# Attention residual moved from a Vector-engine add to accumulating DMAs: ScalarE copies output rows out of PSUM, and Pool adds input rows and then bias rows to x1 in DRAM

A Trainium2 kernel in raw Bass, reviewed for correctness before it was run.

## The reference

~~~python
import numpy as np
import jax
import jax.numpy as jnp
def _softmax(x, axis=-1):
    return jax.nn.softmax(x, axis=axis)
def _gelu(x):
    return jax.nn.gelu(x, approximate=True)
def _silu(x):
    return jax.nn.silu(x)
def _sigmoid(x):
    return jax.nn.sigmoid(x)
def _layernorm(x, axis=-1, eps=1e-05):
    m = jnp.mean(x, axis=axis, keepdims=True)
    v = jnp.var(x, axis=axis, keepdims=True)
    return (x - m) / jnp.sqrt(v + eps)
def _scatter_add(tgt, idx, src, axis=0):
    return tgt.at[idx].add(src)
def _segment_sum(src, seg, n):
    return jax.ops.segment_sum(src, seg, n)
kernel_name = 'mk_xattn_ffn_d1_seqx_r2_a729a8'
def setup_inputs(seed: int=0):
    np.random.seed(seed)
    _w = jnp.asarray
    def _rec_inputs():
        import jax
        import jax.numpy as jnp
        _rk = jax.random.key(seed)
        x = 7.22e-05 + 1 * jax.random.normal(jax.random.fold_in(_rk, 1), (8, 1024, 512), jnp.float32)
        _lenS = 1024 - jax.random.randint(jax.random.fold_in(_rk, 7), (8,), 0, max(1, 1024 // 4) + 1, jnp.int32)
        _lenS2 = 64 - jax.random.randint(jax.random.fold_in(_rk, 8), (8,), 0, max(1, 64 // 4) + 1, jnp.int32)
        _ctx_768P = jax.random.normal(jax.random.fold_in(_rk, 11), (8, 16, 384), jnp.float32)
        _ctx_768c = jax.random.dirichlet(jax.random.fold_in(_rk, 511), 0.3 * jnp.ones((16,), jnp.float32), (8, 64))
        _ctx_768t = jnp.einsum('bsk,bkd->bsd', _ctx_768c, _ctx_768P)
        _ctx_768t = _ctx_768t * jax.lax.rsqrt(jnp.mean(jnp.square(_ctx_768t)) + 1e-12) * 0.953939
        ctx_768 = -0.000191848 + 0.999787 * (_ctx_768t + 0.3 * jax.random.normal(jax.random.fold_in(_rk, 611), (8, 64, 384), jnp.float32))
        return (x, ctx_768)
    x, ctx_768 = _rec_inputs()
    def _L0_xattn_setup():
        import jax, jax.numpy as jnp
        import numpy as np
        NUM_HEADS = 16
        CLAMP = 10000.0
        key = jax.random.key(seed)
        ks = jax.random.split(key, 8)
        B, Nq, Nkv, Cq, Ckv = (4, 1024, 1024, 512, 384)
        s_q = 1.0 / np.sqrt(Cq)
        s_kv = 1.0 / np.sqrt(Ckv)
        return {'query': jax.random.normal(ks[0], (B, Nq, Cq), jnp.float32), 'key_value': jax.random.normal(ks[1], (B, Nkv, Ckv), jnp.float32), 'Wq': jax.random.normal(ks[2], (Cq, Cq), jnp.float32) * s_q, 'bq': jnp.zeros((Cq,), jnp.float32), 'Wk': jax.random.normal(ks[3], (Ckv, Cq), jnp.float32) * s_kv, 'bk': jnp.zeros((Cq,), jnp.float32), 'Wv': jax.random.normal(ks[4], (Ckv, Cq), jnp.float32) * s_kv, 'bv': jnp.zeros((Cq,), jnp.float32), 'Wo': jax.random.normal(ks[5], (Cq, Cq), jnp.float32) * s_q, 'bo': jnp.zeros((Cq,), jnp.float32)}
    _L0_xattn_all = _L0_xattn_setup()
    _L0_xattn_in = {k: v for k, v in _L0_xattn_all.items() if k in ('Wq', 'bq', 'Wk', 'bk', 'Wv', 'bv', 'Wo', 'bo')}
    del _L0_xattn_all
    def _L0_ffn_setup():
        import jax, jax.numpy as jnp
        import numpy as np
        B, S, D_MODEL, D_FF = (4, 1024, 512, 2048)
        def _quantum_transform(hidden, theta, w_real, w_imag):
            imag = w_imag * jnp.sin(theta + hidden * 0.1)
            quantum_phase = jnp.cos(theta) * w_real + jnp.sin(theta) * w_imag
            return hidden + quantum_phase * imag * 0.1
        key = jax.random.key(seed)
        ks = jax.random.split(key, 8)
        return {'x': jax.random.normal(ks[0], (B, S, D_MODEL), dtype=jnp.float32), 'W1': jax.random.normal(ks[1], (D_MODEL, D_FF), dtype=jnp.float32) * (1.0 / np.sqrt(D_MODEL)), 'b1': jnp.zeros((D_FF,), dtype=jnp.float32), 'quantum_phases': jax.random.normal(ks[2], (D_FF,), dtype=jnp.float32) * (2.0 * np.pi), 'quantum_weights_real': jax.random.normal(ks[3], (D_FF,), dtype=jnp.float32) * 0.1, 'quantum_weights_imag': jax.random.normal(ks[4], (D_FF,), dtype=jnp.float32) * 0.1, 'W2': jax.random.normal(ks[5], (D_FF, D_MODEL), dtype=jnp.float32) * (1.0 / np.sqrt(D_FF)), 'b2': jnp.zeros((D_MODEL,), dtype=jnp.float32)}
    _L0_ffn_all = _L0_ffn_setup()
    _L0_ffn_in = {k: v for k, v in _L0_ffn_all.items() if k in ('W1', 'b1', 'quantum_phases', 'quantum_weights_real', 'quantum_weights_imag', 'W2', 'b2')}
    del _L0_ffn_all
    return {'x': x, 'ctx_768': ctx_768, 'L0_xattn_Wq': _L0_xattn_in['Wq'], 'L0_xattn_bq': _L0_xattn_in['bq'], 'L0_xattn_Wk': _L0_xattn_in['Wk'], 'L0_xattn_bk': _L0_xattn_in['bk'], 'L0_xattn_Wv': _L0_xattn_in['Wv'], 'L0_xattn_bv': _L0_xattn_in['bv'], 'L0_xattn_Wo': _L0_xattn_in['Wo'], 'L0_xattn_bo': _L0_xattn_in['bo'], 'L0_ffn_W1': _L0_ffn_in['W1'], 'L0_ffn_b1': _L0_ffn_in['b1'], 'L0_ffn_quantum_phases': _L0_ffn_in['quantum_phases'], 'L0_ffn_quantum_weights_real': _L0_ffn_in['quantum_weights_real'], 'L0_ffn_quantum_weights_imag': _L0_ffn_in['quantum_weights_imag'], 'L0_ffn_W2': _L0_ffn_in['W2'], 'L0_ffn_b2': _L0_ffn_in['b2']}
def reference(x, ctx_768, L0_xattn_Wq, L0_xattn_bq, L0_xattn_Wk, L0_xattn_bk, L0_xattn_Wv, L0_xattn_bv, L0_xattn_Wo, L0_xattn_bo, L0_ffn_W1, L0_ffn_b1, L0_ffn_quantum_phases, L0_ffn_quantum_weights_real, L0_ffn_quantum_weights_imag, L0_ffn_W2, L0_ffn_b2):
    import jax
    import jax.numpy as jnp
    def _L0_xattn_ref(query, key_value, Wq, bq, Wk, bk, Wv, bv, Wo, bo):
        import jax, jax.numpy as jnp
        import numpy as np
        NUM_HEADS = 16
        CLAMP = 10000.0
        B, Nq, Cq = query.shape
        Nkv = key_value.shape[1]
        H = NUM_HEADS
        D = Cq // H
        scale = D ** (-0.5)
        q = (query @ Wq + bq).reshape(B, Nq, H, D).transpose(0, 2, 1, 3)
        k = (key_value @ Wk + bk).reshape(B, Nkv, H, D).transpose(0, 2, 1, 3)
        v = (key_value @ Wv + bv).reshape(B, Nkv, H, D).transpose(0, 2, 1, 3)
        attn = jnp.einsum('bhqd,bhkd->bhqk', q, k) * scale
        attn = jnp.clip(attn, -CLAMP, CLAMP)
        attn = jax.nn.softmax(attn, axis=-1)
        attn = jnp.where(jnp.any(jnp.isnan(attn)), jnp.asarray(1.0 / Nkv, attn.dtype), attn)
        x = jnp.einsum('bhqk,bhkd->bqhd', attn, v).reshape(B, Nq, Cq)
        return x @ Wo + bo
    def _L0_ffn_ref(x, W1, b1, quantum_phases, quantum_weights_real, quantum_weights_imag, W2, b2):
        import jax, jax.numpy as jnp
        import numpy as np
        B, S, D_MODEL, D_FF = (4, 1024, 512, 2048)
        def _quantum_transform(hidden, theta, w_real, w_imag):
            imag = w_imag * jnp.sin(theta + hidden * 0.1)
            quantum_phase = jnp.cos(theta) * w_real + jnp.sin(theta) * w_imag
            return hidden + quantum_phase * imag * 0.1
        hidden = jnp.einsum('bsd,df->bsf', x, W1) + b1
        q = _quantum_transform(hidden, quantum_phases, quantum_weights_real, quantum_weights_imag)
        act = jax.nn.relu(q)
        return jnp.einsum('bsf,fd->bsd', act, W2) + b2
    x = x + _L0_xattn_ref(_layernorm(x, axis=-1), ctx_768, L0_xattn_Wq, L0_xattn_bq, L0_xattn_Wk, L0_xattn_bk, L0_xattn_Wv, L0_xattn_bv, L0_xattn_Wo, L0_xattn_bo)
    x = x + _L0_ffn_ref(_layernorm(x, axis=-1), L0_ffn_W1, L0_ffn_b1, L0_ffn_quantum_phases, L0_ffn_quantum_weights_real, L0_ffn_quantum_weights_imag, L0_ffn_W2, L0_ffn_b2)
    return x
_drawn_inputs = setup_inputs
def setup_inputs(seed=0):
    import zlib
    import numpy as np
    out = dict(_drawn_inputs(seed))
    spreads = {'L0_xattn_bq': (0.0, 0.385),
     'L0_xattn_bk': (0.0, 2.0),
     'L0_xattn_bv': (0.0, 0.1),
     'L0_xattn_bo': (0.0, 0.1),
     'L0_ffn_b1': (0.0, 0.1),
     'L0_ffn_b2': (0.0, 0.1)}
    factors = {'L0_ffn_quantum_phases': 8.0,
     'L0_ffn_quantum_weights_real': 42.361,
     'L0_ffn_quantum_weights_imag': 8.0}
    for name, (base, spread) in spreads.items():
        noise = np.random.default_rng([zlib.crc32(name.encode()), seed]).standard_normal(out[name].shape)
        drawn = base * np.exp(spread * noise) if base else spread * noise
        out[name] = jnp.asarray(drawn.astype(out[name].dtype))
    for name, factor in factors.items():
        out[name] = (out[name] * factor).astype(out[name].dtype)
    return out
~~~

## The kernel before

This version passed the check below.

Parts that the change does not touch are left out, as marked.

~~~python
from contextlib import ExitStack
import math
import numpy as np
import concourse.bass as bass
from concourse import mybir
F32 = mybir.dt.float32
F32R = mybir.dt.float32r
I32 = mybir.dt.int32
ALU = mybir.AluOpType
ACT = mybir.ActivationFunctionType
AX_X = mybir.AxisListType.X
P = 128
BANKS, BANK = 8, 512
B, N, C = 8, 1024, 512
HEADS, KEYS, CK = 16, 64, 384
FF = 2048
D = C // HEADS
SCALE = float(D) ** -0.5
CLAMP = 10000.0
EPS = 1e-5
TOK = 512
TILES = B * N // TOK
TPB = N // TOK
NB = TOK // P
KC = C // P
KK = CK // P
HG = P // D
GROUPS = TILES * KC
GB = TPB * KC
SG = HG * KEYS
PAIRS = HG // 2
FC = FF // P
HALF1 = FC // 2
FP = FC // 2
FFN_PAIRS = TILES // 2
PLAIN = 2
STEPS_F = (FFN_PAIRS - 1) * FP
PRODUCTS = ("P1", "P6", "P4", "P2", "P5", "P7", "P3")
NP = len(PRODUCTS)
OPERANDS = ("B11", "B21", "T1", "T2", "T4", "T3", "B22")
MOVING = {"P1": "B11", "P2": "B21", "P3": "B22", "P4": "T4", "P5": "T1", "P6": "T2", "P7": "T3"}
BANK_OF = {"P1": 0, "P2": 0, "P6": 1, "P7": 1, "P5": 2, "P3": 2, "P4": 3}
OPENS = ("P1", "P6", "P5", "P4")
OPERAND_SUMS = ("T1", "T2", "T4", "T3")
# ... lines 45 to 47 left out
ROUND = 1.5 * 2.0 ** 23
TWO_PI = 2.0 * math.pi
SIN_SCALE = 6.283185
PI_DOWN = 3.1415925
PI_A = 6.28125
PI_B = float(np.float32(np.round((TWO_PI - PI_A) * 2.0 ** 20) / 2.0 ** 20))
PI_C = TWO_PI - PI_A - PI_B
LAG_A = 2
LAG_B = 3
SCORE_BUFS = 3
STAGE = 2
LATE_STAGE = STAGE + NB
ACTS = LAG_B + 1
XBUFS = 2
O_BUFS = 7
STEPS_A = GROUPS + LAG_A + NB
SWEPT = FC - 2
XT_AT = (1, 2, 6, 8, 9, 10, 11)
FIRST_XT_AT = (24, 25, 29, 30, 31)
FIRST_SUMS_AT = (28, 29, 30, 31)
T_SUMS_AT = (4, 5, 7, 8)
SUMS_AT, SUMS_EACH = 2, 3
GUARDED = TILES - 2
CONSTS = 5
WARM = 30, 2
PAR_REDUCED = 19
S_BANKS = NB * SG // BANK
TURNED = 2
# ... lines 76 to 89 left out
LAST_Y_BANKS = (5, 4, 7, 6, 5, 4)
XT0_BANKS = (3, 4, 6, 7)
K_BANKS, K_STEPS = (2, 3, 7, 5), (None, None, None, 1)
V_BANKS, V_STEPS = (2, 6, 2, 6), (0, 0, 1, 3)
K_SPLIT_STEPS = (None, None, 0, 1)
V_SPLIT_STEPS, V_LO_STEPS = (0, 1, 2, 5), (1, 2, 4, 6)
WO_STEPS = (3, 4, 5, 5)
WO_BY_POOL = (1, 3)
WARM_BANK = 1
# ... lines 99 to 107 left out
def xattn_ffn(nc, x, ctxt, wq, bq, wk, bk, wv, bv, wo, bo, w1, b1, phases, w_real, w_imag,
# ... lines 109 to 113 left out
    with stack:
        def sem(name):
            return stack.enter_context(nc.semaphore(name))
        def sems(name, n):
            return [sem(f"{name}{i}") for i in range(n)]
        def sbuf(where, name, shape, dt=F32):
            return where.enter_context(nc.sbuf_tensor(name, shape, dt))
# ... lines 121 to 213 left out
        psum = stack.enter_context(nc.psum_tensor("psum", [P, BANKS, BANK], F32))
# ... lines 215 to 223 left out
        kt_psum, kt_hi_done, kt_lo_done = sem("kt_psum"), sem("kt_hi_done"), sem("kt_lo_done")
        kt_stored = sems("kt_stored", KC)
        quarters_in, kbd_in = sems("quarters_in", KC), sems("kbd_in", PAIRS)
        kbd_first = w2_in = quarters_in
        vn_psum, vn_done, vn_hi_done, vn_lo_done = (sem(n) for n in ("vn_psum", "vn_done", "vn_hi_done", "vn_lo_done"))
        vn_stored = sem("vn_stored")
        vbd_in = sems("vbd_in", PAIRS)
        bq_scaled = par_sin = sem("bq_scaled")
        mean_step, mean_moved = sem("mean_step"), sem("mean_moved")
        par_step = sem("par_step")
        x_in = sems("x_in", XBUFS)
        first_in = sems("first_in", NB)
        res_in, x1_stored = sems("res_in", NB), sems("x1_stored", NB)
        out_stored, last_stored = sems("out_stored", XBUFS), sem("last_stored")
        weights_in = sems("weights_in", W1_SLOTS)
        wq_in, wo_in, w1_in = weights_in[:KC], weights_in[KC:], weights_in
        stage_in = sems("stage_in", STAGE) + kt_stored
        w_hi_done, w_lo_done = sem("w_hi_done"), sem("w_lo_done")
        stats_done, eps_done, rstd_done, xn_done = (sem(n) for n in ("stats_done", "eps_done", "rstd_done", "xn_done"))
        stats_raw, shift_rows_done = sem("stats_raw"), sem("shift_rows_done")
        q_full_done, halves_done = sem("q_full_done"), sem("halves_done")
        xt_psum, xt_hi_done, xt_lo_done = sem("xt_psum"), sem("xt_hi_done"), sem("xt_lo_done")
        q_psum, q_hi_done, q_lo_done = sem("q_psum"), sem("q_hi_done"), sem("q_lo_done")
        s_psum, clip_done, square_done = sem("s_psum"), sem("clip_done"), sem("square_done")
        top_done, shift_done, exp_done = sem("top_done"), sem("shift_done"), sem("exp_done")
# ... lines 249 to 272 left out
        FFN_CHUNKS = len(ffn_chunks)
# ... lines 274 to 310 left out
        def scaled_tile(i):
            T = i // KC + 2
            return 1 if i == 1 else T if i % KC == KC - 1 and T < TILES else None
        def half_rows(part):
            return slice(part * NB // 2, (part + 1) * NB // 2)
        def biased_tile(i):
            t, late = divmod(i - LAG_A - 2 * KC - 1, KC)
            return t if t >= 0 and not late else None
# ... lines 319 to 322 left out
        SQ = 32
# ... lines 324 to 340 left out
        TURNED_TILES = TILES - TURNED
# ... lines 342 to 348 left out
        PLACE = {"B11": raw_operand("B11"), "B21": raw_operand("B21"), "B12": raw_operand("B12"),
# ... lines 350 to 407 left out
        def _(sp):
            def load_chunk(n):
                if STAGE <= n < HALF1 + STAGE:
                    sp.wait_ge(w_lo_done, SPLIT0 + n - STAGE + 1)
                elif n >= HALF1 + LATE_STAGE:
                    sp.wait_ge(w_lo_done, SPLIT0 + n - LATE_STAGE + 1)
                sp.dma_start(as_chunk(n, stage_row(n)), chunk_source(n)).then_inc(stage_in[stage_slot(n)], 16)
            def load_x(t):
                if t >= XBUFS:
                    sp.wait_ge(xt_lo_done, KC * (t - XBUFS + 1))
                sp.dma_start(x_sb[t % XBUFS][:], x_rows[t]).then_inc(x_in[t % XBUFS], 16)
            def carry_out(T, half):
                sp.wait_ge(a_turned, 2 * (T - TURNED) + half + 1)
# ... lines 421 to 465 left out
            def store_part(half, n):
                sp.wait_ge(w_lo_done, w1_split[FC - 1 if half else HALF1 - 1])
                w1_half = (w1b if half else w1a)[:].rearrange("p (g f) s k m -> p g f s (k m)", f=2)
                name, part = W1_PARTS[n // 2], n % 2
# ... lines 470 to 473 left out
            for blk in range(NB):
                sp.dma_start(x_sb[0][:, blk, :], x_rows[0][:, blk, :]).then_inc(first_in[blk], 16)
            sp.dma_start(ctxt_sb[:], ctxt.rearrange("(k p) n -> p k n", p=P)).then_inc(ctx_in, 16)
            sp.dma_start(wk_sb[:], wk.rearrange("(k p) c -> p k c", p=P)).then_inc(kw_in, 16)
# ... lines 478 to 481 left out
            for k in range(KC):
                sp.dma_start(res[:, k, :], wo[k * P:(k + 1) * P, :]).then_inc(wo_in[k], 16)
            place_first_keys(0)
            load_x(1)
# ... lines 486 to 494 left out
            place_first_keys(3)
            store_keys(3)
            store_values(1)
            for n in range(STAGE):
                load_chunk(n)
            sp.dma_start(bo_row[:], bo.partition_broadcast(P)).then_inc(bo_in, 16)
            load_x(3)
            store_values(2)
            carry_out(TURNED, 0)
            carry_out(TURNED, 1)
            carry_back(TURNED)
            store_values(3)
            sp.wait_ge(w_lo_done, 2 * KC)
            for blk in range(NB):
                sp.dma_start(res[:, blk, :], x_rows[0][:, blk, :]).then_inc(res_in[blk], 16)
            for n in range(TILES * NB):
                t, blk = divmod(n, NB)
                b, T = n // GB + 1, n // NB + 3
                if blk == 1 and t + 4 < TILES:
                    load_x(t + 4)
                if blk == NB - 2 and T < TILES:
                    carry_out(T, 0)
                if blk == NB - 1 and T < TILES:
                    carry_back(T)
                if b < B:
                    if n % GB == 0:
                        place_keys(b, 0)
                    if n % GB == 2:
                        place_keys(b, 1)
                    if n % GB == 3:
                        place_values(b, 0)
                    if n % GB == 5:
                        place_values(b, 1)
                if blk == NB - 2 and T < TILES:
                    carry_out(T, 1)
                sp.wait_ge(y_done, n + 1)
                sp.dma_start(x1_rows[t][:, blk, :], res[:, blk, :]).then_inc(x1_stored[blk], 16)
                if 0 < n < TILES * NB - NB + 1:
                    t1, blk1 = divmod(n + NB - 1, NB)
                    sp.wait_ge(x1_stored[blk1], 16 * t1)
                    sp.dma_start(res[:, blk1, :], x_rows[t1][:, blk1, :]).then_inc(res_in[blk1], 16)
                if blk == NB - 1 and t < HALF1:
                    load_chunk(STAGE + t)
                if blk == NB - 1 and HALF1 <= t < HALF1 + 2 * len(W1_PARTS):
                    store_part(0, t - HALF1)
                if n == NB * GUARDED + 1:
                    sp.wait_ge(guard_done, 1)
                    sp.wait_ge(x1_biased, 16 * 2)
                    sp.wait_ge(xt_lo_done, KC * TILES)
                    for blk1 in range(NB):
                        sp.dma_start(x_sb[0][:, blk1, :], x1_rows[0][:, blk1, :]).then_inc(first_in[blk1], 16)
                    sp.dma_start(x_sb[1][:], x1_rows[1]).then_inc(x_in[1], 16)
            def rows_out(T, half):
                w = turned_at(T)
# ... lines 549 to 581 left out
            def store_w2(c):
                sp.wait_ge(w_lo_done, w2_split[c])
                sp.dma_start(w2s[c], w2_ring[:, c % W2_SLOTS].bitcast(F32).rearrange("p s x -> p (s x)"))\
                    .then_inc(w2_stored[c % W2_SLOTS], 16)
# ... lines 586 to 591 left out
            def load_rows(T):
# ... lines 593 to 600 left out
                sp.wait_ge(x1_biased, 16 * (T + 1))
                sp.dma_start(x_sb[T % 2][:], x1_rows[T]).then_inc(x_in[T % 2], 16)
            def load_acc(T):
                if T >= 2:
                    sp.wait_ge(out_stored[T % 2], 16 * (T // 2))
                elif T == 1:
                    sp.wait_ge(w_lo_done, SPLIT0 + FFN_CHUNKS)
                sp.wait_ge(x1_biased, 16 * (T + 1))
                sp.dma_start(acc[:, T % 2], x1_rows[T]).then_inc(acc_in[T % 2], 16)
            def store_acc(T):
                sp.wait_ge(y2_done, NB * (T + 1))
# ... lines 612 to 614 left out
            for blk in range(NB):
                sp.wait_ge(x1_stored[blk], 16 * TILES)
            for n in later_chunks(1):
                load_chunk(n)
# ... lines 619 to 699 left out
        def _(pool):
# ... lines 701 to 714 left out
                if T >= 2:
                    pool.wait_ge(xn_done, T - 1)
                pool.tensor_tensor(rstd[:, T % 2, :], var_eps[:, T % 2, :], minus_half[:], ALU.pow)\
                    .then_inc(rstd_done, 1)
            def values_to_lo(n):
                pool.wait_ge(vn_hi_done, n + 1)
                pool.tensor_tensor(v_parts[:, :, 1, :], by_pair(v_sb[:, n, :]), v_parts[:, :, 0, :].bitcast(F32), ALU.subtract)\
                    .then_inc(vn_lo_done, 1)
            def q_to_lo(i):
                pool.wait_ge(q_hi_done, i + 1)
                pool.tensor_tensor(q_lo[:, i % 2, :], q_full[:], q_hi[:, i % 2, :].bitcast(F32), ALU.subtract)\
                    .then_inc(q_lo_done, 1)
            def add_bias_rows(t):
                for blk in range(NB):
                    pool.wait_ge(x1_stored[blk], 16 * (t + 1))
                if t:
                    pool.wait_ge(x1_biased, 16 * t)
                pool.dma_start(x1_rows[t], bo_row[:].unsqueeze(1).to_broadcast([P, NB, C]), accum_op=ALU.add)\
                    .then_inc(x1_biased, 16)
            rsqrt(0)
            def reduce_phase(dst, src, tmp, part, done):
                pool.tensor_scalar(tmp, src, 1.0 / TWO_PI, ROUND, ALU.mult, ALU.add).then_inc(par_step, 1)
                pool.wait_ge(par_step, done + 1)
                pool.tensor_scalar(tmp, tmp, ROUND, None, ALU.subtract).then_inc(par_step, 1)
                pool.wait_ge(par_step, done + 2)
                for n, two_pi_part in enumerate((PI_A, PI_B, PI_C)):
                    pool.tensor_scalar(part, tmp, -two_pi_part, None, ALU.mult).then_inc(par_step, 1)
                    pool.wait_ge(par_step, done + 3 + 2 * n)
                    pool.tensor_tensor(dst, dst if n else src, part, ALU.add).then_inc(par_step, 1)
                    pool.wait_ge(par_step, done + 4 + 2 * n)
            pool.wait_ge(par_in, 64)
            reduce_phase(red[:, 1, :], par[:, 0, :], red[:, 0, :], red[:, 5, :], 0)
            pool.tensor_scalar(red[:, 2, :], red[:, 1, :], math.pi / 2, None, ALU.add).then_inc(par_step, 1)
            pool.wait_ge(par_step, 9)
            reduce_phase(red[:, 7, :], red[:, 2, :], red[:, 0, :], red[:, 5, :], 9)
            pool.tensor_scalar(red[:, 3, :], red[:, 1, :], PI_DOWN, -PI_DOWN, ALU.min, ALU.max).then_inc(par_step, 1)
            pool.tensor_scalar(red[:, 4, :], red[:, 7, :], PI_DOWN, -PI_DOWN, ALU.min, ALU.max).then_inc(par_step, 1)
            pool.wait_ge(par_step, PAR_REDUCED)
            pool.tensor_scalar(red[:, 6, :], par[:, 3, :], 0.1, None, ALU.mult).then_inc(par_step, 1)
            pool.wait_ge(par_step, PAR_REDUCED + 1)
            pool.tensor_tensor(red[:, 2, :], red[:, 6, :], red[:, 1, :], ALU.add).then_inc(par_step, 1)
            pool.wait_ge(par_step, PAR_REDUCED + 2)
            pool.tensor_scalar(u_shift[:], red[:, 2, :], 1.0 / TWO_PI, None, ALU.mult).then_inc(par_step, 1)
            pool.tensor_scalar(p_shift[:], red[:, 1, :], 1.0 / TWO_PI, None, ALU.mult).then_inc(par_step, 1)
            def scale_rows(i):
                if i:
# ... lines 761 to 764 left out
            for i in range(GROUPS + 1):
# ... lines 766 to 780 left out
                    rows = prob[:, i % SCORE_BUFS]
                    pool.tensor_tensor(rows, rows, top[:, i % 2, :].unsqueeze(2).to_broadcast([P, NB * HG, KEYS]),
                                       ALU.subtract).then_inc(shift_done, 1)
                if i + 1 < GROUPS and i not in (KC, KC + 1):
                    q_to_lo(i + 1)
                if scales_last(i):
                    scale_rows(i)
                if has_burst(i):
                    rsqrt(scaled_tile(i + 1))
                if biased_tile(i) == 0:
                    pool.wait_ge(bo_in, 16)
                if biased_tile(i) is not None:
                    add_bias_rows(biased_tile(i))
                for k in WO_BY_POOL:
                    if WO_STEPS[k] == i:
                        pool.wait_ge(w_hi_done, KC + k + 1)
                        pool.tensor_tensor(wo_lo[:, k, :], res[:, k, :], wo_hi[:, k, :].bitcast(F32), ALU.subtract)\
                            .then_inc(w_lo_done, 1)
            pool.wait_ge(nan_count, 4)
            count = pool.alloc_register("rows_without_nan")
            pool.reg_load(count, ok_count[0:1, 0:1])
            fixed = [0, 0, 0]
            def loaded(tile, rows):
                pool.dma_start(tile, rows).then_inc(fix_in, 16)
                fixed[0] += 1
# ... lines 806 to 838 left out
            def fold(tile, room, width, adds, moves):
                while width > 1:
# ... lines 841 to 843 left out
                    pool.wait_ge(mean_moved, 16 * moves)
                    pool.tensor_tensor(tile[0:width], tile[0:width], room[0:width], ALU.add).then_inc(mean_step, 1)
                    adds += 1
                    pool.wait_ge(mean_step, adds)
                return adds, moves
            def mean_outputs():
# ... lines 850 to 852 left out
                for quad in range(B // NB):
                    for b in range(NB):
                        for s, to in enumerate((tile, room)):
# ... lines 856 to 858 left out
                            pool.wait_ge(mean_moved, 16 * moves)
                    pool.tensor_tensor(tile[0:KEYS], tile[0:KEYS], room[0:KEYS], ALU.add).then_inc(mean_step, 1)
                    adds += 1
                    pool.wait_ge(mean_step, adds)
# ... lines 863 to 867 left out
                for k in range(KC):
# ... lines 869 to 871 left out
                    pool.wait_ge(mean_moved, 16 * moves)
                pool.tensor_scalar(means, means, 1.0 / KEYS, None, ALU.mult).then_inc(mean_step, 1)
                adds += 1
                pool.wait_ge(mean_step, adds)
# ... lines 876 to 879 left out
                for quad in range(B // NB):
                    for b in range(NB):
                        pool.tensor_tensor(tile[:], weights, means[:, :, NB * quad + b].unsqueeze(2).to_broadcast([P, KC, C]),
                                           ALU.mult).then_inc(mean_step, 1)
                        pool.wait_ge(mean_step, adds + 1)
                        pool.tensor_tensor(tile[:, 0:2, :], tile[:, 0:2, :], tile[:, 2:4, :], ALU.add).then_inc(mean_step, 1)
                        pool.wait_ge(mean_step, adds + 2)
                        pool.tensor_tensor(room[:, b, :], tile[:, 0, :], tile[:, 1, :], ALU.add).then_inc(mean_step, 1)
                        adds += 3
                        pool.wait_ge(mean_step, adds)
                    adds, moves = fold(room, tile, P, adds, moves)
                    pool.dma_start(u_quads[quad:quad + 1], room[0:1]).then_inc(mean_moved, 16)
                    moves += 1
                    pool.wait_ge(mean_moved, 16 * moves)
            with pool.If_ne(count, P):
                pool.wait_ge(xt_lo_done, KC * TILES)
                mean_outputs()
                pool.wait_ge(x1_biased, 16 * GUARDED)
                for t in range(GUARDED):
                    uniform(t, lambda x: x[t], x_sb[0][:], x_sb[1][:, 0, :], x_sb[1][:, 1, :], t // TPB)
            pool.memset(ones[:], 1.0).then_inc(guard_done, 1)
            rsqrt(TILES)
            for t in range(GUARDED, TILES):
                add_bias_rows(t)
            spare = kt[:].bitcast(F32).rearrange("p g s c -> p (g s) c")
            with pool.If_ne(count, P):
                pool.wait_ge(x1_biased, 16 * TILES)
                for m in range((TILES - GUARDED) * NB):
                    t, blk = GUARDED + m // NB, m % NB
                    uniform(GUARDED + m, lambda x: x[t][:, blk:blk + 1, :], spare[:, 0:1, :], spare[:, 1, :], spare[:, 2, :],
                            t // TPB)
            pool.memset(ones[:], 1.0).then_inc(last_done, 1)
            for j in range(FC + HALF1):
                pool.wait_ge(turns_done, j + 1)
                if j == 3:
                    rsqrt(TILES + 1)
# ... lines 916 to 941 left out
        def _(act):
# ... lines 943 to 946 left out
            def split_hi(n):
                act.wait_ge(stage_in[stage_slot(n)], staged(n))
                kind, f = ffn_chunks[n]
                if kind == "w2" and f >= W2_SLOTS:
                    act.wait_ge(f_psum, f - W2_SLOTS + 1)
                    act.wait_ge(w2_stored[f % W2_SLOTS], 16 * (f // W2_SLOTS))
                act.activation(chunk_home(n)[0], as_chunk(n, stage_row(n)), ACT.Copy).then_inc(w_hi_done, 1)
            def xt_to_hi(T, k, bank):
                act.wait_ge(xt_psum, min(T, TURNED) * KC + k + 1)
                act.activation(xt_hi[:, k, :], psum[:, bank, :], ACT.Copy).then_inc(xt_hi_done, 1)
            def layer_rows(T, blocks, half_done=None):
                if 0 < T < TILES:
                    act.wait_ge(x_in[T % XBUFS], x_loads(T))
# ... lines 960 to 967 left out
            def q_to_hi(i):
# ... lines 969 to 977 left out
                act.wait_ge(q_full_done, i + 1)
                act.activation(q_hi[:, i % 2, :], q_full[:], ACT.Copy).then_inc(q_hi_done, 1)
            def values_to_hi(n):
                act.wait_ge(vn_done, n + 1)
                if n:
                    act.wait_ge(vn_stored, 16 * n)
                act.activation(v_parts[:, :, 0, :], by_pair(v_sb[:, n, :]), ACT.Copy).then_inc(vn_hi_done, 1)
            act.wait_ge(bq_in, 16)
            act.activation(bq_sb[:], bq_sb[:], ACT.Copy, scale=SCALE).then_inc(bq_scaled, 1)
            act.wait_ge(first_in[0], 16)
            layer_rows(0, range(1))
            act.wait_ge(ctx_in, 16)
            for k in range(KK):
                act.activation(ctxt_hi[:, k, :], ctxt_sb[:, k, :], ACT.Copy).then_inc(ctxt_hi_done, 1)
            def weights_to_hi(hi, raw, raw_in):
                act.wait_ge(raw_in, 16)
                for k in range(KK):
                    act.activation(hi[:, k, :], raw[:, k, :], ACT.Copy).then_inc(kv_hi_done, 1)
            def keys_to_hi(g):
                act.wait_ge(kt_psum, g + 1)
# ... lines 998 to 1003 left out
                    .then_inc(kt_hi_done, 1)
            weights_to_hi(wk_hi, wk_sb, kw_in)
            for k in range(KC):
                xt_to_hi(0, k, xt_bank(0, k))
                act.wait_ge(wq_in[k], 16)
                act.activation(wq_hi[:, k, :], wq_raw[:, k * C:(k + 1) * C], ACT.Copy, scale=SCALE)\
                    .then_inc(w_hi_done, 1)
                if k == 2:
                    keys_to_hi(0)
            weights_to_hi(wv_hi, wv_sb, vw_in)
            keys_to_hi(1)
            q_to_hi(0)
            for i in range(GROUPS + LAG_A):
                t, g = divmod(i, KC)
                late = i - LAG_A
                if i == KC * (TURNED - 1):
                    layer_rows(TURNED, half_blocks(0), rows_half)
                if turns_both(i):
                    layer_rows(t + 1, half_blocks(0), rows_half)
                    layer_rows(t + 1, half_blocks(1))
                if g == KC - 1 and 1 <= t <= HALF1:
                    if t == 1:
                        act.wait_ge(vn_lo_done, B // 2)
                    split_hi(t - 1)
                if i < GROUPS:
# ... lines 1029 to 1034 left out
                if late >= 0:
                    for j in range(PAIRS):
                        act.wait_ge(pt_psum, late * PAIRS + j + 1)
                        if late and j == 0:
                            act.wait_ge(o_psum, late)
                        act.activation(pt_hi[:, j, :], psum[:, pt_bank(i, j), :], ACT.Copy).then_inc(pt_hi_done, 1)
                if i + 1 < GROUPS:
                    q_to_hi(i + 1)
# ... lines 1043 to 1046 left out
                if has_turned(i):
# ... lines 1048 to 1050 left out
                    for k in range(KC):
                        act.activation(by_square(xt_hi[:, k, :]), x_channels(t + 1, k), ACT.Copy).then_inc(xt_hi_done, 1)
                if i < GROUPS:
                    act.wait_ge(shift_done, i + 1)
                    rows = prob[:, i % SCORE_BUFS]
                    act.activation(rows, rows, ACT.Exp).then_inc(exp_done, 1)
                if i == KC * (TURNED - 1):
                    layer_rows(TURNED, half_blocks(1))
                if i in K_SPLIT_STEPS:
                    keys_to_hi(K_SPLIT_STEPS.index(i))
                if i == 1:
                    values_to_hi(1)
                    layer_rows(1, range(NB))
                if late >= 0:
                    act.wait_ge(o_psum, late + 1)
                    if late >= O_BUFS:
                        act.wait_ge(y_psum, NB * ((late - O_BUFS) // KC + 1))
                    act.activation(o_hi[:, late % O_BUFS, :], psum[:, o_bank(i), :], ACT.Copy).then_inc(o_hi_done, 1)
                if i in V_SPLIT_STEPS and i != 1:
                    values_to_hi(V_SPLIT_STEPS.index(i))
                for k in range(KC):
                    if WO_STEPS[k] == i + 1:
                        act.wait_ge(wo_in[k], 16)
                        act.activation(wo_hi[:, k, :], res[:, k, :], ACT.Copy).then_inc(w_hi_done, 1)
            act.wait_ge(par_step, PAR_REDUCED + 4)
            act.activation(red[:, 5, :], red[:, 3, :], ACT.Sin)
            act.activation(red[:, 6, :], red[:, 4, :], ACT.Sin).then_inc(par_sin, 1)
            layer_rows(TILES, range(NB))
            act.wait_ge(q_psum, GROUPS)
            for k in range(KC):
                xt_to_hi(TILES, k, k)
            def operand_hi(T, j):
                name = OPERANDS[j]
                if name in ("B11", "B21"):
                    for half in range(2):
                        act.wait_ge(a_back[half], 16 * (turned_at(2 * T) + 1))
                elif name == "B22":
                    for half in range(2):
                        act.wait_ge(a_back[half], 16 * (turned_at(2 * T + 1) + 1))
                else:
                    act.wait_ge(t_done, 4 * (T - 1) + OPERAND_SUMS.index(name) + 1)
# ... lines 1092 to 1097 left out
                if T == 1 and name == "T4":
                    act.wait_ge(sums_done, 4 * FP)
                act.activation(operand_out(j, 0), operand_in(j), ACT.Copy).then_inc(xo_hi_done, 1)
            def sum_to_hi(p, half):
                act.wait_ge(sums_done, 4 * p + 3 + half)
# ... lines 1103 to 1124 left out
            def keep_p1(i):
# ... lines 1126 to 1128 left out
                act.wait_ge(v_done, i)
                act.activation(p1_sb[:], psum[:, BANK_OF["P1"], :], ACT.Copy).then_inc(p1_done, 1)
            def turn(i, kind):
                p, q = i % FP, chain_at(i, kind)
# ... lines 1133 to 1171 left out
            for j in range(PLAIN * FC):
                if j == FC - 1:
# ... lines 1174 to 1176 left out
                    for k in range(KC):
                        act.activation(by_square(xt_hi[:, k, :]), x_channels(1, k), ACT.Copy).then_inc(xt_hi_done, 1)
                plain_turn(j)
                whole(j)
# ... lines 1181 to 1235 left out
        def _(dve):
# ... lines 1237 to 1288 left out
            def split_lo(n):
                hi, lo = chunk_home(n)
                dve.wait_ge(w_hi_done, SPLIT0 + n + 1)
                dve.scalar_tensor_tensor(out=lo, in0=as_chunk(n, stage_row(n)), scalar=1.0,
                                         in1=hi.bitcast(F32), op0=ALU.mult, op1=ALU.subtract).then_inc(w_lo_done, 1)
            w_re, w_im = par[:, 1, :], par[:, 2, :]
            dve.memset(kbd[:].bitcast(F32), 0.0).then_inc(kbd_zeroed, 1)
# ... lines 1296 to 1311 left out
            def values_rows(n):
                dve.wait_ge(vn_psum, n + 1)
                if n == 0:
                    dve.wait_ge(bv_row_in, 16)
                dve.tensor_tensor(v_sb[:, n, :], psum[:, V_BANKS[n], :], bv_row[:], ALU.add).then_inc(vn_done, 1)
            def weights_to_lo(lo, raw, hi, done):
                for k in range(KK):
# ... lines 1319 to 1322 left out
            for k in range(KC):
                xt_to_lo(0, k, xt_bank(0, k))
                dve.wait_ge(w_hi_done, k + 1)
                dve.scalar_tensor_tensor(out=wq_lo[:, k, :], in0=wq_raw[:, k * C:(k + 1) * C], scalar=SCALE,
                                         in1=wq_hi[:, k, :].bitcast(F32), op0=ALU.mult, op1=ALU.subtract)\
                    .then_inc(w_lo_done, 1)
                if k == 1:
                    keys_to_lo(0)
# ... lines 1331 to 1363 left out
                if i < GROUPS:
                    dve.wait_ge(clip_done, S_BANKS * (i + 1))
                    if i >= 2:
                        dve.wait_ge(shift_done, i - 1)
                    dve.reduce_max(top[:, i % 2, :], prob[:, i % SCORE_BUFS], AX_X).then_inc(top_done, 1)
            def pt_to_lo(i):
                late = i - LAG_A
                if 0 <= late < GROUPS:
                    for j in range(PAIRS):
                        dve.wait_ge(pt_hi_done, late * PAIRS + j + 1)
                        dve.tensor_tensor(pt_lo[:, j, :], psum[:, pt_bank(i, j), :], pt_hi[:, j, :].bitcast(F32),
                                          ALU.subtract).then_inc(pt_lo_done, 1)
            def output_row(i):
                n = i - LAG_A - KC
                if 0 <= n < TILES * NB:
                    dve.wait_ge(res_in[n % NB], 16 * (n // NB + 1))
                    dve.wait_ge(y_psum, n + 1)
                    dve.tensor_tensor(res[:, n % NB, :], psum[:, y_bank(i), :], res[:, n % NB, :], ALU.add)\
                        .then_inc(y_done, 1)
            for i in range(STEPS_A):
                t, g = divmod(i, KC)
                if has_turned(i - 1):
                    clip_scores(i)
                    o_to_lo(i)
                    top_of_scores(i)
                    if scaled_tile(i):
                        layer_shift(scaled_tile(i))
                    pt_to_lo(i)
                    output_row(i - 1)
                    sum_and_inverse(i)
                elif has_burst(i - 1):
                    clip_scores(i)
                    top_of_scores(i)
                    o_to_lo(i)
                    layer_shift(scaled_tile(i))
                    pt_to_lo(i)
                    sum_and_inverse(i)
                elif i == KC:
                    clip_scores(i)
                    top_of_scores(i)
                    pt_to_lo(i)
# ... lines 1405 to 1470 left out
                for k in range(KC):
                    if WO_STEPS[k] == i and k not in WO_BY_POOL:
                        dve.wait_ge(w_hi_done, KC + k + 1)
                        dve.scalar_tensor_tensor(out=wo_lo[:, k, :], in0=res[:, k, :], scalar=1.0,
                                                 in1=wo_hi[:, k, :].bitcast(F32), op0=ALU.mult, op1=ALU.subtract)\
                            .then_inc(w_lo_done, 1)
                if g == KC - 1 and 1 <= t <= HALF1:
                    split_lo(t - 1)
                if i == GROUPS:
                    dve.wait_ge(nan_psum, 1)
                    dve.tensor_copy(ok_count[:], psum[0:1, 0, 0:1]).then_inc(nan_count, 1)
                if i == STEPS_A - 3:
                    layer_stats(TILES, range(NB))
                    layer_shift(TILES)
                if i == STEPS_A - 1:
                    for k in range(KC):
                        xt_to_lo(TILES, k, k)
                if not has_turned(i):
                    output_row(i)
            def operand_lo(T, j):
                dve.wait_ge(xo_hi_done, NP * (T - 1) + j + 1)
                dve.tensor_tensor(operand_out(j, 1), operand_in(j), operand_out(j, 0).bitcast(F32), ALU.subtract)\
                    .then_inc(xo_lo_done, 1)
            def sum_to_lo(p, half):
                dve.wait_ge(sum_hi_done, 2 * p + half + 1)
                out = sum_out[:, p % 2, 2 * half:2 * half + 2]
                dve.tensor_tensor(out[:, :, 1, :], sums[:, 2 * half:2 * half + 2, :], out[:, :, 0, :].bitcast(F32), ALU.subtract)\
                    .then_inc(sum_lo_done, 1)
            def sum_u(i):
                T, p = 1 + i // FP, i % FP
                dve.wait_ge(prod, at_prod(i, "P6"))
# ... lines 1502 to 1520 left out
            def hidden_22(i):
# ... lines 1522 to 1524 left out
                rows = late_hid[:, 2 * p + 1, :]
                dve.tensor_tensor(rows, psum[:, BANK_OF["P5"], :], rows, ALU.add).then_inc(c22_done, 1)
            def hidden_12(i):
                p = i % FP
                dve.wait_ge(prod, at_prod(i, "P3"))
                dve.wait_ge(u_done, i + 1)
                rows = late_hid[:, 2 * p, :]
                dve.tensor_tensor(rows, psum[:, BANK_OF["P3"], :], rows, ALU.add).then_inc(c12_done, 1)
            def fraction(q):
                dve.wait_ge(whole_done, q + 1)
                dve.scalar_tensor_tensor(out=frac[:, q % 2, :], in0=frac[:, q % 2, :], scalar=ROUND, in1=turns[:, q % 2, :],
                                         op0=ALU.subtract, op1=ALU.subtract).then_inc(frac_done, 1)
            def wave(q):
# ... lines 1538 to 1547 left out
                dve.scalar_tensor_tensor(out=rows, in0=frac[:, q % 2, :], scalar=gain[:, f:f + 1], in1=rows,
                                         op0=ALU.mult, op1=ALU.add).then_inc(wave_done, 1)
            def positive_lo(e):
                r = e % (2 * FC)
# ... lines 1552 to 1556 left out
            def add_outputs(T):
                for n in range(NB):
# ... lines 1559 to 1566 left out
                    rows = acc[:, T % 2, n, :]
                    dve.tensor_tensor(rows, psum[:, Y2_BANK + n, :], rows, ALU.add).then_inc(y2_done, 1)
            def add_last_bias(T, half):
                dve.wait_ge(acc_in[T % 2], 16 * (T // 2 + 1))
# ... lines 1571 to 1932 left out
def kernel(x, ctx_768, L0_xattn_Wq, L0_xattn_bq, L0_xattn_Wk, L0_xattn_bk, L0_xattn_Wv, L0_xattn_bv, L0_xattn_Wo,
# ... lines 1934 to 1949 left out
    for name, a in laid_out.items():
        a = np.ascontiguousarray(a)
        arrays[f"in_{name}"] = a
        args.append(nc.dram_tensor(f"in_{name}", a.shape, mybir.dt.from_np(a.dtype), kind="ExternalInput").ap())
    out = nc.dram_tensor("out", (B, N, C), F32, kind="ExternalOutput").ap()
    x1_dram = nc.dram_tensor("x1_dram", (B * N, C), F32, kind="Internal").ap()
    v_dram = nc.dram_tensor("v_dram", (B, KEYS, 2, 2, 2 * P), F32, kind="Internal").ap()
    k_dram = nc.dram_tensor("k_dram", (P, KC, 2, B * KEYS), F32, kind="Internal").ap()
    u_dram = nc.dram_tensor("u_dram", (B, C), F32, kind="Internal").ap()
    turn_dram = nc.dram_tensor("turn_dram", (2, NB, P // NB, NB, 2 * C // NB), F32, kind="Internal").ap()
    w1s = nc.dram_tensor("w1s", (FP, NP, P, 4 * P), F32, kind="Internal").ap()
    w2s = nc.dram_tensor("w2s", (FC, P, 2 * C), F32, kind="Internal").ap()
# ... lines 1962 to 1965 left out
~~~

## The change

The change takes the residual add away from VectorE and drops the preload of x rows into `res`. ScalarE copies each finished output row block from PSUM to `res`, and SP stores it to `x1_rows`. Pool then adds `x_rows[t]` in DRAM with an accumulating DMA. The output-bias accumulate follows two steps behind it, so that Pool does not stall on the first accumulate, and a new semaphore `x1_summed` orders the two.

~~~diff
--- before.py
+++ after.py
@@ -232,9 +232,9 @@
         mean_step, mean_moved = sem("mean_step"), sem("mean_moved")
         par_step = sem("par_step")
         x_in = sems("x_in", XBUFS)
         first_in = sems("first_in", NB)
-        res_in, x1_stored = sems("res_in", NB), sems("x1_stored", NB)
+        x1_stored, x1_summed = sems("x1_stored", NB), sem("x1_summed")
         out_stored, last_stored = sems("out_stored", XBUFS), sem("last_stored")
         weights_in = sems("weights_in", W1_SLOTS)
         wq_in, wo_in, w1_in = weights_in[:KC], weights_in[KC:], weights_in
         stage_in = sems("stage_in", STAGE) + kt_stored
@@ -503,11 +503,8 @@
             carry_out(TURNED, 0)
             carry_out(TURNED, 1)
             carry_back(TURNED)
             store_values(3)
-            sp.wait_ge(w_lo_done, 2 * KC)
-            for blk in range(NB):
-                sp.dma_start(res[:, blk, :], x_rows[0][:, blk, :]).then_inc(res_in[blk], 16)
             for n in range(TILES * NB):
                 t, blk = divmod(n, NB)
                 b, T = n // GB + 1, n // NB + 3
                 if blk == 1 and t + 4 < TILES:
@@ -528,12 +525,8 @@
                 if blk == NB - 2 and T < TILES:
                     carry_out(T, 1)
                 sp.wait_ge(y_done, n + 1)
                 sp.dma_start(x1_rows[t][:, blk, :], res[:, blk, :]).then_inc(x1_stored[blk], 16)
-                if 0 < n < TILES * NB - NB + 1:
-                    t1, blk1 = divmod(n + NB - 1, NB)
-                    sp.wait_ge(x1_stored[blk1], 16 * t1)
-                    sp.dma_start(res[:, blk1, :], x_rows[t1][:, blk1, :]).then_inc(res_in[blk1], 16)
                 if blk == NB - 1 and t < HALF1:
                     load_chunk(STAGE + t)
                 if blk == NB - 1 and HALF1 <= t < HALF1 + 2 * len(W1_PARTS):
                     store_part(0, t - HALF1)
@@ -723,11 +716,16 @@
             def q_to_lo(i):
                 pool.wait_ge(q_hi_done, i + 1)
                 pool.tensor_tensor(q_lo[:, i % 2, :], q_full[:], q_hi[:, i % 2, :].bitcast(F32), ALU.subtract)\
                     .then_inc(q_lo_done, 1)
-            def add_bias_rows(t):
+            def add_input_rows(t):
+                if t:
+                    pool.wait_ge(x1_summed, 16 * t)
                 for blk in range(NB):
                     pool.wait_ge(x1_stored[blk], 16 * (t + 1))
+                pool.dma_start(x1_rows[t], x_rows[t], accum_op=ALU.add).then_inc(x1_summed, 16)
+            def add_bias_rows(t):
+                pool.wait_ge(x1_summed, 16 * (t + 1))
                 if t:
                     pool.wait_ge(x1_biased, 16 * t)
                 pool.dma_start(x1_rows[t], bo_row[:].unsqueeze(1).to_broadcast([P, NB, C]), accum_op=ALU.add)\
                     .then_inc(x1_biased, 16)
@@ -789,9 +787,11 @@
                     rsqrt(scaled_tile(i + 1))
                 if biased_tile(i) == 0:
                     pool.wait_ge(bo_in, 16)
                 if biased_tile(i) is not None:
-                    add_bias_rows(biased_tile(i))
+                    add_input_rows(biased_tile(i))
+                if biased_tile(i - 2) is not None:
+                    add_bias_rows(biased_tile(i - 2))
                 for k in WO_BY_POOL:
                     if WO_STEPS[k] == i:
                         pool.wait_ge(w_hi_done, KC + k + 1)
                         pool.tensor_tensor(wo_lo[:, k, :], res[:, k, :], wo_hi[:, k, :].bitcast(F32), ALU.subtract)\
@@ -899,8 +899,9 @@
                     uniform(t, lambda x: x[t], x_sb[0][:], x_sb[1][:, 0, :], x_sb[1][:, 1, :], t // TPB)
             pool.memset(ones[:], 1.0).then_inc(guard_done, 1)
             rsqrt(TILES)
             for t in range(GUARDED, TILES):
+                add_input_rows(t)
                 add_bias_rows(t)
             spare = kt[:].bitcast(F32).rearrange("p g s c -> p (g s) c")
             with pool.If_ne(count, P):
                 pool.wait_ge(x1_biased, 16 * TILES)
@@ -1012,8 +1013,17 @@
                     keys_to_hi(0)
             weights_to_hi(wv_hi, wv_sb, vw_in)
             keys_to_hi(1)
             q_to_hi(0)
+            def output_row(i):
+                n = i - LAG_A - KC
+                if 0 <= n < TILES * NB:
+                    act.wait_ge(y_psum, n + 1)
+                    if n < NB:
+                        act.wait_ge(w_lo_done, 2 * KC)
+                    else:
+                        act.wait_ge(x1_stored[n % NB], 16 * (n // NB))
+                    act.activation(res[:, n % NB, :], psum[:, y_bank(i), :], ACT.Copy).then_inc(y_done, 1)
             for i in range(GROUPS + LAG_A):
                 t, g = divmod(i, KC)
                 late = i - LAG_A
                 if i == KC * (TURNED - 1):
@@ -1060,8 +1070,9 @@
                     keys_to_hi(K_SPLIT_STEPS.index(i))
                 if i == 1:
                     values_to_hi(1)
                     layer_rows(1, range(NB))
+                output_row(i)
                 if late >= 0:
                     act.wait_ge(o_psum, late + 1)
                     if late >= O_BUFS:
                         act.wait_ge(y_psum, NB * ((late - O_BUFS) // KC + 1))
@@ -1071,12 +1082,16 @@
                 for k in range(KC):
                     if WO_STEPS[k] == i + 1:
                         act.wait_ge(wo_in[k], 16)
                         act.activation(wo_hi[:, k, :], res[:, k, :], ACT.Copy).then_inc(w_hi_done, 1)
+            for i in range(GROUPS + LAG_A, STEPS_A - 2):
+                output_row(i)
             act.wait_ge(par_step, PAR_REDUCED + 4)
             act.activation(red[:, 5, :], red[:, 3, :], ACT.Sin)
             act.activation(red[:, 6, :], red[:, 4, :], ACT.Sin).then_inc(par_sin, 1)
             layer_rows(TILES, range(NB))
+            for i in range(STEPS_A - 2, STEPS_A):
+                output_row(i)
             act.wait_ge(q_psum, GROUPS)
             for k in range(KC):
                 xt_to_hi(TILES, k, k)
             def operand_hi(T, j):
@@ -1372,15 +1387,8 @@
                     for j in range(PAIRS):
                         dve.wait_ge(pt_hi_done, late * PAIRS + j + 1)
                         dve.tensor_tensor(pt_lo[:, j, :], psum[:, pt_bank(i, j), :], pt_hi[:, j, :].bitcast(F32),
                                           ALU.subtract).then_inc(pt_lo_done, 1)
-            def output_row(i):
-                n = i - LAG_A - KC
-                if 0 <= n < TILES * NB:
-                    dve.wait_ge(res_in[n % NB], 16 * (n // NB + 1))
-                    dve.wait_ge(y_psum, n + 1)
-                    dve.tensor_tensor(res[:, n % NB, :], psum[:, y_bank(i), :], res[:, n % NB, :], ALU.add)\
-                        .then_inc(y_done, 1)
             for i in range(STEPS_A):
                 t, g = divmod(i, KC)
                 if has_turned(i - 1):
                     clip_scores(i)
@@ -1388,9 +1396,8 @@
                     top_of_scores(i)
                     if scaled_tile(i):
                         layer_shift(scaled_tile(i))
                     pt_to_lo(i)
-                    output_row(i - 1)
                     sum_and_inverse(i)
                 elif has_burst(i - 1):
                     clip_scores(i)
                     top_of_scores(i)
@@ -1484,10 +1491,8 @@
                     layer_shift(TILES)
                 if i == STEPS_A - 1:
                     for k in range(KC):
                         xt_to_lo(TILES, k, k)
-                if not has_turned(i):
-                    output_row(i)
             def operand_lo(T, j):
                 dve.wait_ge(xo_hi_done, NP * (T - 1) + j + 1)
                 dve.tensor_tensor(operand_out(j, 1), operand_in(j), operand_out(j, 0).bitcast(F32), ALU.subtract)\
                     .then_inc(xo_lo_done, 1)
~~~

## The check

The check is the build for the chip, then a run in the instruction-level simulator with its race detector on. The run must end, and the outputs must be finite and agree with the reference within bounds. The ways it can end:

A. it passes
B. a data race: two accesses to the same memory (SBUF, PSUM or DRAM) that nothing orders, a PSUM bank conflict among them
C. a semaphore race: a wait that different increments can meet, or an increment or clear that is not ordered with a wait and can change what the wait sees
D. deadlock or hang: instructions wait on each other for ever, whether the build finds the cycle, the simulator stops, or the run times out
E. NaN or inf turns up in an output or on the way
F. wrong values: finite, but they differ from the reference by more than the check allows
G. a read of memory that was never written or still holds another tile's data, or an access out of bounds
H. the build refuses the kernel: no space, an operand or instruction that the hardware rules do not allow, or a check of the builder such as low-precision accumulation
I. the chip stops the program with an error

## The review, before the run

Sizes: TILES = 16, KC = NB = 4, GROUPS = 64, LAG_A = 2, STEPS_A = 70, GUARDED = 14.

**Bias schedule on Pool (least trusted).** `biased_tile(i)` divides `i - LAG_A - 2 * KC - 1` = i − 11 by 4. Tile t therefore falls on i = 11 + 4t, and tile 13 on i = 63. The Pool loop is `for i in range(GROUPS + 1)`, so its last i is 64.
- Before the change, `add_bias_rows(biased_tile(i))` covered tiles 0 to 13 inside the loop. The tail `for t in range(GUARDED, TILES)` covered 14 and 15, so all 16 were done.
- Now `add_input_rows(biased_tile(i))` still covers 0 to 13.
- The bias goes through `biased_tile(i - 2)`, which puts tile t on i = 13 + 4t. Tile 12 is at i = 61 and tile 13 would need i = 65, which the loop never reaches. The tail still starts at 14, so nobody issues the bias add for tile 13.

Counting `x1_biased`: tiles 0 to 12 give 13 · 16 = 208.
- In the tail, `add_input_rows(14)` passes. `x1_summed` has 14 · 16 = 224, and the rows of tile 14 (n = 56..59) get stored, because `guard_done` was raised before the tail and SP can leave n = 57.
- `add_bias_rows(14)` then meets `pool.wait_ge(x1_biased, 16 * t)` = 224. Only Pool's own bias DMAs increment this semaphore, and the next one stands behind this wait. Pool stops for ever.
- `last_done` and `rsqrt(TILES + 1)` never come. Any FFN load of tile 13 or later, through `sp.wait_ge(x1_biased, 16 * (T + 1))`, cannot pass either.
- The `If_ne` branch with `16 * GUARDED` would block as well, but a run without NaN does not enter it.

**DRAM x1 rows.** The store of `res` is followed by the input accumulate after all four `x1_stored[blk]` reach 16(t+1). The bias accumulate waits for `x1_summed` at 16(t+1). The Trainium skill's page "DMA: Bandwidth & Descriptors" requires waiting on the earlier DMA's semaphore before accumulating on the same bytes, and issuing accumulation from GpSimd. Both hold.

**res reuse.** ACT overwrites block n % 4 after `x1_stored[n % NB]` reaches 16 · (n // 4), which is the store of row n − 4. The first four rows wait for `w_lo_done` ≥ 8, all wq and wo splits. The first FFN split cannot stand in for a missing one, since its hi half is issued by ACT at i = 7, after output_row(6). Safe.

**Output row counts.** ACT runs i = 6..65, then 66 and 67, then 68 and 69. That is n = 0..63, once each and in order, so `y_done` reaches 64 as before.

**ACT against PE.** At i ≡ 1 mod 4 the old ACT code already waited in the same step for the same y count, through the `O_BUFS` wait. y(i) uses o_hi from steps up to i − 1. Steps 68 and 69 come after `layer_rows(TILES)`, so PE's transposes for that tile can get their rows first. No early cycle is visible.

**ACT against SP.** SP's `load_x` and carry waits depend on work that ACT or VectorE does at earlier places. `carry_back` is issued before the next tile's ACT read. No cycle found.

**PSUM banks.** The reader of `y_bank` changes from VectorE to ScalarE. The PE waits are not shown. If they name `y_done`, the release still holds. If PE relied on VectorE's program order, a race could appear earlier. This is the main residual doubt.

**Numerics and dtypes.** Everything on this path is fp32, and the order of addition stays the same: the input rows first, then the bias rows. The source and destination views of the accumulate match in shape as used elsewhere. No unwritten memory is read: `res` is fully written before its store.

**Leftover name.** `res_in` is gone, and every visible use is removed.

Chances: A 3%, B 5%, C 1%, D 87%, E 0.5%, F 1.5%, G 0.5%, H 1%, I 0.5%.

Forecast: D

## The result

The version deadlocked.

~~~text
DeadlockException: Deadlock detected!
simulate(): machine quiescent with 5 timeline(s) still parked — deadlock:
  core 0 I-12150: parked on SemWait { wait: SyncWait { sync_type: semaphore, id: 205, ant_name: Some("guard_done"), wait_mode: sem_ge_imm, wait_value: Some(2), wait_reg: None }, receive_overhead_ns: 11 }
  core 0 I-19821: parked on SemWait { wait: SyncWait { sync_type: semaphore, id: 171, ant_name: Some("w_lo_done"), wait_mode: sem_ge_imm, wait_value: Some(17), wait_reg: None }, receive_overhead_ns: 12 }
  core 0 I-4177: parked on SemWait { wait: SyncWait { sync_type: semaphore, id: 247, ant_name: Some("x1_biased"), wait_mode: sem_ge_imm, wait_value: Some(224), wait_reg: None }, receive_overhead_ns: 8 }
  core 0 I-670: parked on SemWait { wait: SyncWait { sync_type: semaphore, id: 205, ant_name: Some("guard_done"), wait_mode: sem_ge_imm, wait_value: Some(2), wait_reg: None }, receive_overhead_ns: 0 }
  core 0 I-6805: parked on SemWait { wait: SyncWait { sync_type: semaphore, id: 205, ant_name: Some("guard_done"), wait_mode: sem_ge_imm, wait_value: Some(2), wait_reg: None }, receive_overhead_ns: 4 }
  Core 0: PL waits for an instruction of its own.
  The program has branches, so an instruction said to be still to come may never run.
  Core 0: PL is stuck at I-4177 (DMACopy, kernel.py:730): x1_biased (Sem247) is 208 and must be >= 224. PL I-4177 (DMACopy, kernel.py:730) would add 16, but PL is stuck at it; 1 more instruction would add to it.
  Core 0: DVE is stuck at I-12150 (EventSemaphore, just before kernel.py:1307): guard_done (Sem205) is 1 and must be >= 2. PL I-4319 (Memset, kernel.py:912) would add 1, but comes 72 instructions after I-4177, where PL is stuck.
  Core 0: SP is stuck at I-670 (EventSemaphore, just before kernel.py:414): guard_done (Sem205) is 1 and must be >= 2. PL I-4319 (Memset, kernel.py:912) would add 1, but comes 72 instructions after I-4177, where PL is stuck.
  Core 0: ACT is stuck at I-6805 (EventSemaphore, just before kernel.py:954): guard_done (Sem205) is 1 and must be >= 2. PL I-4319 (Memset, kernel.py:912) would add 1, but comes 72 instructions after I-4177, where PL is stuck.
  Core 0: PE is stuck at I-19821 (EventSemaphore, just before kernel.py:1711): w_lo_done (Sem171) is 16 and must be >= 17. DVE I-12151 (TensorScalarPtr, kernel.py:1307) would add 1, but comes 1 instruction after I-12150, where DVE is stuck; 23 more instructions would add to it.
~~~

## The repair

A later version passed the same check. Against the failing version:

~~~diff
--- before.py
+++ after.py
@@ -790,18 +790,19 @@
                 if biased_tile(i) is not None:
                     add_input_rows(biased_tile(i))
                 if biased_tile(i - 2) is not None:
                     add_bias_rows(biased_tile(i - 2))
                 for k in WO_BY_POOL:
                     if WO_STEPS[k] == i:
                         pool.wait_ge(w_hi_done, KC + k + 1)
                         pool.tensor_tensor(wo_lo[:, k, :], res[:, k, :], wo_hi[:, k, :].bitcast(F32), ALU.subtract)\
                             .then_inc(w_lo_done, 1)
+            add_bias_rows(GUARDED - 1)
             pool.wait_ge(nan_count, 4)
             count = pool.alloc_register("rows_without_nan")
             pool.reg_load(count, ok_count[0:1, 0:1])
             fixed = [0, 0, 0]
             def loaded(tile, rows):
                 pool.dma_start(tile, rows).then_inc(fix_in, 16)
                 fixed[0] += 1
                 pool.wait_ge(fix_in, 16 * fixed[0])
             def added(instruction):
~~~

## Why

The fault is a missing increment, so this is not a cycle of engines. The two-step delay given to the bias accumulate pushes the last tile past the end of Pool's loop.

**The schedule.** `biased_tile(i)` does `divmod(i - LAG_A - 2 * KC - 1, KC)`, that is `divmod(i - 11, 4)`, and names a tile only when the remainder is 0. Tile t falls on i = 11 + 4t. Pool's loop is `for i in range(GROUPS + 1)`, so its last i is 64. Before the change tile 13 fell on i = 63, with one step to spare. The tail, `for t in range(GUARDED, TILES)`, takes tiles 14 and 15.

The new line `if biased_tile(i - 2) is not None:` puts the bias of tile t on i = 13 + 4t. Tile 12 falls on i = 61, and tile 13 would need i = 65. The delay needs two steps and the loop has one. `add_input_rows(13)` still runs at i = 63, but no instruction in the loop or the tail adds the bias of tile 13.

**The arithmetic.** Tiles 0 to 12 bring `x1_biased` to 13 · 16 = 208. In the tail, Pool issues the `guard_done` memset, `rsqrt(TILES)`, `add_input_rows(14)` and then `add_bias_rows(14)`. That last call waits with `pool.wait_ge(x1_biased, 16 * t)` for 224. The tool shows this: PL stuck at I-4177, kernel.py:730, which counted from the hunk header is the bias DMA, with 208 against 224. The "1 more instruction" that would add to it fits tile 15. Both remaining adders stand at or behind the wait.

**The other engines.** Counted from the hunk header, kernel.py:912 is the memset that says `last_done`. The tool says this memset adds to `guard_done`, so the two names appear to share a semaphore. On Pool this memset comes after the stuck DMA. SP, ACT and DVE wait for `guard_done` to reach 2, so they wait for Pool. PE waits for `w_lo_done` 17, which a DVE instruction would add just after the wait that holds DVE. Pool waits for none of them.

The `If_ne` branch contains its own wait for `16 * GUARDED` = 224, placed earlier on Pool. Pool got past it, so that branch was not taken.

**The repair.** It is one line after the loop, `add_bias_rows(GUARDED - 1)`, which is tile 13. Its waits can be met: `x1_summed` reaches 14 · 16 = 224 from the accumulate at i = 63, and `x1_biased` stands at 208. The DMA raises `x1_biased` to 224, and tile 14 can go on. The line also comes before the `If_ne` branch, so the wait for 224 there can be met too.

This is a cure, because the accumulate that had vanished now runs. Lowering the wait instead would have left tile 13 without `bo`, a drawn bias of spread 0.1 (not run).

**Not settled.** The evidence does not show whether the two-step delay saves any time. The definition of `last_done` and the waits near lines 414, 954 and 1307 are known only through the tool's text. The repaired version kept every other part of the change and passed with the race detector on, so no other fault that this check sees is left.

## On a chip

A chip would hang as well: Pool would wait for an increment that no instruction ahead of it makes, and the other engines would wait behind it until the execute timed out. This rests on the code's own counts and on the Trainium skill's page "Debugging Trainium Hangs", which lists unsatisfiable semaphore waits as a cause of kernel hangs; it was not run on a chip.

## The review in hindsight

The forecast and the cause were right. The deciding step was to turn the predicate into loop indices and compare them with the loop's end: "Tile 12 is at i = 61 and tile 13 would need i = 65, which the loop never reaches." Counting `x1_biased` to 208 against 224 then named the exact wait, and the tool printed the same two numbers.

The review also said that FFN loads of tile 13 or later could not pass their wait on `x1_biased`. That follows from the counts, but the run did not get as far as those waits: SP, ACT and DVE were parked on `guard_done` at 2. The review also said that `last_done` would never come, and by the tool's account that memset is the one that adds to `guard_done`.

The main residual doubt, a bank race from moving the reader of `y_bank` to ScalarE, was not borne out: the repaired version keeps that move and passed with the race detector on.

## What to carry to other kernels

When work in a loop is delayed by some steps, compute the index at which the last item now falls and compare it with the loop's last index. Then check that the code after the loop picks up every item that slipped out, as the line added by this repair does. Sum the increments of each semaphore over the whole loop and compare the sum with the first wait after it: here 208 stood against 224.
